# A change to a kernel

A Trainium2 kernel in raw Bass. Each change is traced through the code before it is run; then its result is given, and at the end why.

## The inputs

From the reference program:

~~~python
kernel_name = 'mk_vit_tower_cls_d1_tok_img4096_r4_efc593'
~~~

The reference program's inputs, by name, type and shape:

~~~text
x: float32 [64, 128, 64, 2]
cls_tok: float32 [1, 1, 1024]
L0_tok_log_dt: float32 [128]
L0_tok_B: float32 [128, 64, 2]
L0_tok_inv_A_real: float32 [128, 64]
L0_tok_A_imag: float32 [128, 64]
L0_attn_w_down: float32 [128, 1024]
L0_attn_b_down: float32 [128]
L0_attn_w_up: float32 [1024, 128]
L0_attn_b_up: float32 [1024]
L0_attn_gate1: float32 []
L0_attn_hy_in_w: float32 [552, 128]
L0_attn_hy_conv_w: float32 [288, 1, 7]
L0_attn_hy_conv_b: float32 [288]
L0_attn_hy_dt_bias: float32 [4]
L0_attn_hy_A_log: float32 [4]
L0_attn_hy_D: float32 [4]
L0_attn_hy_fcD_w: float32 [4, 256]
L0_attn_hy_norm_w: float32 [256]
L0_attn_hy_out_w: float32 [128, 256]
L0_ffn_base_W: float32 [1024, 1024]
L0_ffn_base_b: float32 [1024]
L0_ffn_router_W: float32 [15, 1024]
L0_ffn_router_b: float32 [15]
L0_ffn_A: float32 [8, 16, 1024]
L0_ffn_B: float32 [8, 1024, 16]
L0_ffn_expert_map: int32 [15]
~~~

## The kernel

This version passes the check below. Parts that the changes do not touch are left out, as marked.

~~~python
from contextlib import ExitStack
import numpy as np
import concourse.bass as bass
from concourse import mybir
F32 = mybir.dt.float32
F32R = mybir.dt.float32r
I32 = mybir.dt.int32
ALU = mybir.AluOpType
ACT = mybir.ActivationFunctionType
AX = mybir.AxisListType
P = 128
PI = float(np.pi)
# ... lines 13 to 17 left out
class Step:
    def __init__(self, sem, per, unit=1):
        self.sem, self.per, self.unit = sem, per, unit
    def after(self, eng, n, j=None):
# ... lines 22 to 24 left out
        eng.wait_ge(self.sem, (n * self.per + j) * self.unit)
def build(nc, x, cls_tok, log_dt, tok_B, inv_A_real, A_imag, w_down, b_down, w_up, b_up, gate1, in_w,
          conv_w, conv_b, dt_bias, A_log, hy_D, fcD_w, norm_w, out_w, base_W, base_b, router_W, router_b,
          lora_A, lora_B, expert_map, out, pairs=64):
    CS, NHT, NST, _ = x.shape
    DM, HID = w_down.shape
    KC = HID // P
    DIN = out_w.shape[1]
    NH = A_log.shape[0]
    HD = DIN // NH
    DST = (conv_w.shape[0] - DIN) // 2
    TAPS = conv_w.shape[2]
    NE, RK, _ = lora_A.shape
# ... lines 38 to 44 left out
    TILES = pairs + 1
    CLS = pairs
    with ExitStack() as keep:
        def sb(name, shape, dt=F32, ctx=None):
            return (ctx or keep).enter_context(nc.sbuf_tensor(name, shape, dt))
        def sem(name):
            return keep.enter_context(nc.semaphore(name))
# ... lines 52 to 77 left out
        w_lo = sb("w_lo", [P, KC, FW], F32R)
        wdT = sb("wdT", [P, KC, DM])
        wu_hi = sb("wu_hi", [P, HID], F32R)
# ... lines 81 to 89 stand in the diff
        earlier = sb("earlier", [P, P], F32R)
        later = sb("later", [P, P], F32R)
        m_lt = sb("m_lt", [P, CS])
# ... lines 93 to 98 left out
        cw = sb("cw", [P, 2, TAPS])
        cb = sb("cb", [P, 2])
        cwb = sb("cwb", [P, TAPS])
        TP, TJR, TSR = slice(0, 16), slice(16, 32), slice(32, 35)
        TQ, TJI, TSI = slice(35, 51), slice(51, 67), slice(67, 70)
# ... lines 104 to 110 left out
        U = sb("U", [P, 2, 2, P])
# ... lines 112 to 128 left out
        banks = [keep.enter_context(nc.psum_tensor(f"bank{i}", [P, 512], F32)) for i in range(5)]
# ... lines 130 to 132 left out
        NS = len(stage)
# ... lines 134 to 137 left out
        for n, (kind, _) in enumerate(pieces):
            count[n % NS] += 16 * (NE if kind == "b" else 1)
            loaded.append(count[n % NS])
        def weight_job(n, g):
# ... lines 142 to 144 left out
            src = [stage[n % NS][0:rows, (4 * g + k) * P:(4 * g + k + 1) * P] for k in range(4)]
# ... lines 146 to 150 left out
            hi, lo = (wu_hi, wu_lo) if kind == "u" else (lb_hi, lb_lo)
            hi, lo = (w[:, 512 * g:512 * g + 512].rearrange("p (a b) -> p a b", a=4) for w in (hi, lo))
# ... lines 153 to 164 left out
        def angles(dve, c):
            hs = slice(c * HCH, (c + 1) * HCH)
            every = [P, HCH, NL]
            dve.tensor_tensor(frac[:, :, :], lsp[:, :].unsqueeze(1).broadcast_to(every),
                              omt[:, hs].unsqueeze(2).broadcast_to(every), ALU.mult).then_inc(s_near, 1)
# ... lines 170 to 172 left out
            dve.scalar_tensor_tensor(frac[:, :, :], fall[:, :, :], ROUND, frac[:, :, :], ALU.subtract,
                                     ALU.subtract).then_inc(s_turn, 1)
            dve.wait_ge(s_turn, 2 * c + 1)
            dve.tensor_tensor(fall[:, :, :], lst[:, :].unsqueeze(1).broadcast_to(every),
                              sig[:, hs].unsqueeze(2).broadcast_to(every), ALU.mult).then_inc(s_turn, 1)
# ... lines 178 to 189 left out
        def values(dve, c):
# ... lines 191 to 193 left out
            dve.tensor_tensor(both, both, fall[:, :, :].unsqueeze(2).broadcast_to([P, HCH, 2, NL]), ALU.mult).then_inc(s_vals, 1)
        def products(pool, c):
# ... lines 196 to 208 left out
            TT(Vi, rb, ia, ALU.subtract).then_inc(s_tab, 1)
# ... lines 210 to 213 left out
        with ExitStack() as tmp:
            def ts(name, shape, dt=F32):
                return sb(name, shape, dt, tmp)
            inw_s = ts("inw_s", [P, 4, P])
            bc_s = ts("bc_s", [P, P])
            dt_s = ts("dt_s", [2 * NH, P])
# ... lines 220 to 245 left out
            def tsem(name):
                return tmp.enter_context(nc.semaphore(name))
            s_small = tsem("s_small")
            s_first, s_tables, s_onehot = tsem("s_first"), tsem("s_tables"), tsem("s_onehot")
            s_pool, s_dve, s_act = tsem("s_pool"), tsem("s_dve"), tsem("s_act")
            s_zero, s_masks, s_consts = tsem("s_zero"), tsem("s_masks"), tsem("s_consts")
            s_bias, s_sel = tsem("s_bias"), tsem("s_sel")
# ... lines 253 to 262 stand in the diff
            for g in range(2):
# ... lines 264 to 269 stand in the diff
            def _(sp):
                def small(dst, src):
                    sp.dma_start(dst, src).then_inc(s_small, 16)
                sp.dma_start(ldt[:, :], log_dt.unsqueeze(0).broadcast_to([P, NHT])).then_inc(s_first, 16)
# ... lines 274 to 280 left out
                small(inw_s[:, :, :], in_w[0:4 * P, :].rearrange("(a p) d -> p a d", p=P))
                small(dt_s[:, :], in_w[2 * DIN + 2 * DST:2 * DIN + 2 * DST + 2 * NH, :])
# ... lines 283 to 314 left out
            def _(pool):
# ... lines 316 to 366 left out
            def _(pe):
                pe.wait_ge(s_masks, 1)
                pe.wait_ge(s_dup, 4)
                for k in range(4):
                    ins = pe.transpose(banks[7][:, k * P:(k + 1) * P], dup[:, k, :, :].rearrange("p a b -> p (a b)"),
# ... lines 372 to 374 left out
                for k, (src, m, _, lo, _, n) in enumerate(jobs):
                    if n >= 0:
# ... lines 377 to 382 stand in the diff
            @block.scalar
            def _(act):
# ... lines 385 to 390 left out
                act.activation(v["t1"][:, :], banks[7][:, P:2 * P], ACT.Exp).then_inc(s_exps, 1)
# ... lines 392 to 406 left out
                for k, (src, m, dst, lo, scale, n) in enumerate(jobs):
                    act.wait_ge(s_first_wt, k + 1)
                    cols = banks[k % RING][:, 0:len(src) * m].rearrange("p (a b) -> p a b", b=m)
                    act.activation(dst, cols, ACT.Copy, scale=scale).then_inc(s_first_hi, 1)
            @block.vector
            def _(dve):
# ... lines 413 to 430 left out
                for k, src in enumerate((ai_s[:, :], ar_s[:, :], b_s[:, :, 0], b_s[:, :, 1])):
                    dve.tensor_copy(dup[:, k, :, :], src.unsqueeze(2).broadcast_to([P, NST, 2])).then_inc(s_dup, 1)
# ... lines 433 to 503 left out
                put("Gr", TT(V["Gr"], V["Gr"], V["Gi"], ALU.subtract))
# ... lines 505 to 512 left out
                STT(V["be"], V["t1"], evc2m[:, 0:1], V["be"], ALU.mult, ALU.add).then_inc(s_albe, 1)
                after("al")
                values(dve, 0)
# ... lines 516 to 521 stand in the diff
                link(dve.reciprocal(al1[:, :], gate[:, :]))
                link(TS(be1[:, :], al1[:, :], -1.0, 1.0, ALU.mult, ALU.add))
                link(TS(al1[:, :], al1[:, :], 1.0, None, ALU.add))
        T2 = sb("T2", [P, HID])
        XM = sb("XM", [P, P])
        carried = nc.dram_tensor("carried", (TILES, P, HID + P), F32, kind="Internal").ap()
# ... lines 528 to 535 stand in the diff
        ST1 = sb("ST1", [P, 2, 6])
        CX = sb("CX", [P, 2, 4, CS])
        CB = sb("CB", [P, 2, CS])
# ... lines 539 to 543 left out
        RF = sb("RF", [P, 2, 2 * NH, CS], F32R)
        RB = sb("RB", [P, 2, 2 * NH, CS], F32R)
        AS = sb("AS", [P, 2, 2, 2, NH], F32R)
# ... lines 547 to 550 left out
        EX = sb("EX", [P, 2 * NH, CS])
# ... lines 552 to 566 left out
        bO = banks[0:3]
        bR = banks[2]
        SPLIT = (0, C1, C2, HID)
        RH, RL = HC, HC + P
        HT = slice(HC + FW - HID, HC + FW - HID + P)
        bK = banks[3]
        bT = banks[4]
        bX, bY, bZ = banks[5], banks[6], banks[7]
        FC0 = 2 * CS
# ... lines 576 to 584 stand in the diff
                   rt=1, sm=NSM, se=1, hw=1, trh=1, hwe=1, hwl=1, o=3, fin=4)
        S = {}
        for n, c in per.items():
            c, unit = c if isinstance(c, tuple) else (c, 1)
# ... lines 589 to 593 left out
        def wait_carry(eng, t, p):
            if not (isinstance(t, int) and t < 0):
                eng.wait_ge(carry[p], (t - p) * 16 + 32)
        def wait_stored(eng, t, p):
            if not (isinstance(t, int) and t < 0):
                eng.wait_ge(stored[p], (t - p) * 16 + 32)
        def inc(ins, name):
            ins.then_inc(S[name].sem, S[name].unit)
        def wait(eng, n, **at):
            for name, j in at.items():
                S[name].after(eng, n, j)
        def apart(eng):
            eng.nop(nofuse=True)
# ... lines 607 to 634 left out
        with nc.Block() as block:
            @block.sync
            def _(sp):
                def body(i, p):
# ... lines 639 to 642 left out
                    if isinstance(i, int) and i == CLS:
                        wait(sp, i - 2, xh1=1)
                        wait_carry(sp, i - 2, p)
                        sp.dma_start(T[:, p, :], cls_tok[0].broadcast_to([P, HID])).then_inc(S["cls_in"].sem, 16)
                    if active(i, 5, TILES):
                        store(i - 5, 1 - p)
                    if active(i, 3, TILES):
                        src = at(carried, i - 3)
# ... lines 651 to 657 left out
                    if active(i, 0, TILES):
                        dst = at(carried, i)
                        wait(sp, i, gelu=1)
                        apart(sp)
                        sp.dma_start(dst[:, HID:HID + P], U[:, p, 0, :]).then_inc(carry[p], 16)
                        wait(sp, i, tt=1)
                        apart(sp)
# ... lines 665 to 667 left out
                    if isinstance(i, int) and i == CHUNKS - 2:
# ... lines 669 to 671 left out
                        if n > NS:
                            sp.wait_ge(s_wt, 2 * (n - NS))
                        load(sp, n)
# ... lines 675 to 681 stand in the diff
                    tb = tables[t] if isinstance(t, int) else tables[bass.ds(t, 1)].rearrange("a f b k -> (a f) b k")
                    sp.dma_start(TB[:, p, :, :], tb).then_inc(x_in[p], 16)
                    for b in range(2):
                        h = t * 2 + b
                        src = x[:, h, :, :].rearrange("c n r -> c (n r)") if isinstance(t, int) \
                            else x[:, bass.ds(h, 1), :, :].rearrange("c a n r -> c (a n r)")
                        sp.dma_start(XI[CS * b:CS * (b + 1), p, :], src).then_inc(x_in[p], 16)
                def store(t, p):
                    wait(sp, t, fin=4)
                    apart(sp)
                    if isinstance(t, int) and t == CLS:
                        sp.dma_start(out[:, 0, :], HB[0:CS, p, :]).then_inc(stored[p], 16)
                        return
                    for b in range(2):
                        row = t * 2 + b + 1
                        dst = out[:, row, :] if isinstance(t, int) else out[:, bass.ds(row, 1), :].rearrange("c a d -> c (a d)")
# ... lines 698 to 702 left out
            def _(pool):
                def body(i, p):
                    A, A1, D = active(i, 0, CLS), active(i, 0, TILES), active(i, 4, TILES)
                    H, G = active(i, 1, TILES + 2), active(i, 2, TILES + 2)
# ... lines 707 to 710 left out
                    def swap():
                        if A:
                            wait_x(pool, i, p)
                            wait(pool, i - 1, xt=1)
                            apart(pool)
                            xi = XI[:, p, :].rearrange("p (n r) -> p n r", r=2)
                            inc(pool.tensor_copy(XSW[:, :, :], xi[:, :, ::-1]), "xswap")
                    def kernel_q():
                        if A:
                            wait_x(pool, i, p)
                            wait(pool, i - 1, vsum=1)
                            inc(pool.tensor_tensor(V2[:, :, :, :], TB[:, p, :, TQ].unsqueeze(2).broadcast_to([P, 2, 16, 16]),
                                                   TB[:, p, :, TJI].unsqueeze(3).broadcast_to([P, 2, 16, 16]), ALU.mult), "v2")
                    def shift_imag():
# ... lines 725 to 738 stand in the diff
                            wait(pool, r - 1, ns=1)
                            dtB = SP16["dt"][:, 1, :, :].unsqueeze(3).broadcast_to([P, 2, NH, CS])
                            inc(pool.tensor_tensor(NB[:, :, :].rearrange("p (a h) t -> p a h t", a=2),
                                                   GB[:, :, :].unsqueeze(2).broadcast_to([P, 2, NH, CS]), dtB, ALU.mult), "nb")
                    def skip():
                        if G:
                            wait(pool, r, xse=1, dd=1)
                            wait(pool, r - 1, yn=2, tyn=1)
                            inc(pool.tensor_tensor(XD[:, :, :], v3(XS[:, :], HD),
                                                   DD[:, :].unsqueeze(2).broadcast_to([P, 2 * NH, HD]), ALU.mult), "xd")
# ... lines 749 to 758 left out
                    def deviation_1():
                        if A1:
                            wait(pool, i, rs1=1)
                            wait(pool, i - 1, tt=1)
                            apart(pool)
                            inc(pool.tensor_scalar(SD1[:, :], RS1[:, :], 1.0, 1.0, ALU.mult, ALU.add), "sd1")
                    def carry_h():
                        if A1:
# ... lines 767 to 772 stand in the diff
                            wait(pool, td - 1, xh2=1)
                            inc(pool.tensor_tensor(RS2[:, :], VE2[:, :], half_neg[:, 0:1], ALU.pow), "rs2")
                    def decays_back(part):
                        if H:
                            wait(pool, q, asp=2)
                            wait(pool, r, seg=1)
                            inc(pool.tensor_tensor(RB[:, part, :, :], m_gt[:, :].unsqueeze(1).broadcast_to([P, 2 * NH, CS]),
                                                   decays(1, part), ALU.mult), "rb")
                    def add_bc(s):
                        if H:
                            wait(pool, q, cbm=s)
                            if s > 1:
                                wait(pool, q, cbc=s - 1)
                            inc(pool.tensor_tensor(CB[:, :, s:CS], CB[:, :, s:CS], CM[:, s % 3, :, 0:CS - s], ALU.add), "cbc")
                    if isinstance(i, int) and i < LOOP_FROM:
# ... lines 788 to 796 stand in the diff
                        carry_h()
                        add_bc(1)
# ... lines 799 to 805 left out
                        decays_back(1)
                        table_products()
# ... lines 808 to 817 stand in the diff
                        root_1()
                        root_2()
# ... lines 820 to 825 left out
                        decays_back(1)
                        carry_h()
# ... lines 828 to 836 stand in the diff
                        add_bc(1)
                        add_bc(2)
# ... lines 839 to 849 left out
            def _(act):
                def copy(dst, src, name, scale=1.0):
                    inc(act.activation(dst, src, ACT.Copy, scale=scale), name)
                def body(i, p):
                    A, A1 = active(i, 0, CLS), active(i, 0, TILES)
                    D, E = active(i, 4, TILES), active(i, 5, TILES)
                    H, G = active(i, 1, TILES + 2), active(i, 2, TILES + 2)
# ... lines 857 to 866 left out
                    def weight_hi(j):
                        job = job_at(i, j)
                        if job:
                            k, src, m, hi, lo = job
                            act.wait_ge(s_wt, k + 1)
                            cols = RING2[k % 2][:, 0:4 * m].rearrange("p (a b) -> p a b", b=m)
                            act.activation(hi, cols, ACT.Copy).then_inc(s_hi, 1)
                    def conv_first(c):
                        if H:
                            wait(act, q, pin=1 if c < 2 else 3)
                            wait(act, q - 1, trx=1, gram=1)
                            if c < 2:
                                src = bX[:, :].rearrange("p (c g t) -> p c g t", c=2, g=4)[:, c]
                                inc(act.activation(CX[:, c], src, ACT.Identity, bias=cb[:, c:c + 1],
                                                   scale=cw[:, c, TAPS - 1:TAPS]), "conv0")
                            else:
                                src = bY[:, 0:2 * CS].rearrange("p (g t) -> p g t", g=2)
                                inc(act.activation(CB[:, :, :], src, ACT.Identity, bias=cbb[:, 0:1],
                                                   scale=cwb[:, TAPS - 1:TAPS]), "conv0")
                    def keep_bc():
                        if H:
                            wait(act, q, pin=3)
                            wait(act, q - 1, cbm=TAPS - 1)
                            copy(CR[:, :, :], bY[:, 0:2 * CS].rearrange("p (g t) -> p g t", g=2), "conv0")
                    def scale_bc(s):
                        if H:
                            wait(act, q, conv0=4)
                            if s > 3:
                                wait(act, q, cbc=s - 3)
                            else:
                                wait(act, q - 1, cbc=TAPS - 1)
# ... lines 898 to 913 left out
                    def gated_hi():
                        if D:
                            wait(act, td, gt=1)
                            wait(act, td - 1, up=2)
                            copy(GTS[:, 0, :], GT[:, :], "gth")
# ... lines 919 to 926 stand in the diff
                            wait(act, r - 1, xd=1)
                            copy(XS[:, :], bX[:, :], "xse")
# ... lines 929 to 932 left out
                    def keep_h(b, h):
                        if A:
                            wait(act, i, km=b + 1)
                            wait(act, i - 2, xh1=1)
                            wait_carry(act, i - 2, p)
                            copy(T[CS * b:CS * (b + 1), p, HALF * h:HALF * (h + 1)], bK[CS * h:CS * (h + 1), :], "hev")
# ... lines 939 to 951 left out
                    def keep_y():
                        if G:
                            wait(act, r, tyn=1, mm=1)
                            wait(act, r - 1, outp=1)
                            copy(YT[:, :, :].rearrange("p a b -> p (a b)"), bZ[:, :], "yte")
                    def keep_w():
                        if E:
                            wait(act, te, trh=1)
                            wait(act, te - 1, o=3)
                            copy(HWS[:, 0, :], bR[:, HT], "hwe", scale=2.0)
                    def exp_dt():
# ... lines 963 to 968 stand in the diff
                            wait(act, r, yz=1)
                            inc(act.activation(v3(SZ[:, :], DIN), zd[:, :, 0:DIN], ACT.Silu), "sz")
                    def keep_turned(g):
                        if A1:
                            wait(act, i, tr1=g + 1)
                            wait(act, i - 1, down=1)
                            copy(XHT[:, 4 * g:4 * g + 4, :], v3(bT[:, :], P), "xte")
                    def silu_x():
                        if H:
                            wait(act, q, conv=NCONV)
                            cx = CX[:, :, :, :].rearrange("p a b c -> p (a b c)")
                            inc(act.activation(cx, cx, ACT.Silu), "xs")
                    def silu_bc(k):
                        if H:
                            wait(act, q, cbc=TAPS - 1)
                            wait(act, r, gram=1)
                            n, a = slice(32 * (k // 2) + 64 * (k % 2), 32 * (k // 2) + 64 * (k % 2) + DST), k % 2
                            inc(act.activation((BT, CT)[k // 2][:, P * a:P * (a + 1)],
                                               CB[n, :, :].rearrange("p b c -> p (b c)"), ACT.Silu), "xs")
                    def split_hi(g):
                        if D:
                            wait(act, td, tr2=g + 1)
                            wait(act, td - 2, o=3)
                            copy(XHI[:, p, 4 * g:4 * g + 4, :], v3(bT[:, :], P), "xhi")
                    def gelu():
                        if A1:
                            wait(act, i, down=1)
                            wait(act, i - 2, pin=3)
                            wait_carry(act, i - 2, p)
                            inc(act.activation(U[:, p, 0, :], bK[:, 0:P], ACT.Gelu, bias=bdn[:, 0:1]), "gelu")
                    if isinstance(i, int) and i < LOOP_FROM:
                        weight_hi(0)
                        weight_hi(1)
# ... lines 1002 to 1007 stand in the diff
                        weight_hi(5)
                        squares(0)
# ... lines 1010 to 1044 left out
                        silu_bc(3)
                        split_hi(1)
                        gelu()
# ... lines 1048 to 1053 stand in the diff
                        conv_first(0)
                        conv_first(1)
                        norm_y(0)
# ... lines 1057 to 1082 left out
                        silu_bc(1)
                        silu_bc(2)
                        silu_bc(3)
# ... lines 1086 to 1091 stand in the diff
                        keep_h(0, 0)
                        keep_h(0, 1)
                        squares(0)
# ... lines 1095 to 1129 left out
            def _(dve):
                TT, TS, STT = dve.tensor_tensor, dve.tensor_scalar, dve.scalar_tensor_tensor
                def body(i, p):
                    A, A1 = active(i, 0, CLS), active(i, 0, TILES)
                    D, E = active(i, 4, TILES), active(i, 5, TILES)
                    H, G = active(i, 1, TILES + 2), active(i, 2, TILES + 2)
# ... lines 1136 to 1144 left out
                    def weight_lo(j):
                        job = job_at(i, j)
                        if job:
                            k, src, m, hi, lo = job
                            dve.wait_ge(s_hi, k + 1)
                            cols = RING2[k % 2][:, 0:4 * m].rearrange("p (a b) -> p a b", b=m)
                            TT(lo, cols, hi.bitcast(F32), ALU.subtract).then_inc(s_lo, 1)
                    def conv(s, c):
                        if H:
                            if s == 1:
                                wait(dve, q, conv0=2)
                            else:
                                wait(dve, q, conv=2 * (s - 2) + c + 1)
                            src = bX[:, :].rearrange("p (c g t) -> p c g t", c=2, g=4)[:, c]
# ... lines 1159 to 1161 left out
                    def softplus(j):
# ... lines 1163 to 1165 left out
                        if j > 0:
                            wait(dve, q, dtc=j)
                        if j == 0:
                            wait(dve, q, conv0=4)
# ... lines 1170 to 1172 left out
                        elif j == 1:
                            wait(dve, q - 1, edt=1)
                            ins = STT(f["a"], f["x"], -1.0, f["x"], ALU.mult, ALU.min)
                        elif j == 2:
                            wait(dve, q, edt=1)
# ... lines 1178 to 1193 left out
                        elif j == 12:
                            ins = TT(f["aa"], f["dt"],
                                     negA[:, :].unsqueeze(1).unsqueeze(1).broadcast_to([P, 2, 2, NH]), ALU.mult)
                        inc(ins, "dtc")
                    def kernel_p():
                        if A:
                            wait_x(dve, i, p)
                            wait(dve, i - 1, km=2)
                            inc(TT(VB[:, :, :, :], TB[:, p, :, TP].unsqueeze(2).broadcast_to([P, 2, 16, 16]),
                                   TB[:, p, :, TJR].unsqueeze(3).broadcast_to([P, 2, 16, 16]), ALU.mult), "v1")
                    def kernel_sum():
                        if A:
                            wait(dve, i, v2=1, v1=1)
                            inc(TT(VB[:, :, :, :], VB[:, :, :, :], V2[:, :, :, :], ALU.add), "vsum")
                    def shift_real():
# ... lines 1209 to 1215 stand in the diff
                            wait(dve, i, wi=1, wr=1)
                            inc(TT(W[:, :, 1:4, :], W[:, :, 1:4, :], WI[:, :, :, :], ALU.add), "wsum")
                    def gram(d):
                        if G:
                            wait(dve, r, gram=1)
                            wait(dve, r - 1, nb=1, nf=1)
                            gr = bY[:, 0:2 * CS].rearrange("p (a c) -> p a c", a=2)
                            if d == 0:
                                ins = TT(GF[:, :, 1:CS], gr[:, :, 0:CS - 1],
                                         m_lt[:, 1:CS].unsqueeze(1).broadcast_to([P, 2, CS - 1]), ALU.mult)
                            else:
                                ins = TT(GB[:, :, 0:CS - 1], gr[:, :, 1:CS],
                                         m_gt[:, 0:CS - 1].unsqueeze(1).broadcast_to([P, 2, CS - 1]), ALU.mult)
                            inc(ins, "g4")
                    def skip_scale():
                        if G:
                            wait(dve, r, gram=1)
# ... lines 1233 to 1235 left out
                    def gram_forth():
                        if G:
                            wait(dve, r, g4=2)
                            wait(dve, r - 1, outp=1, mm=1)
# ... lines 1240 to 1255 left out
                    def times_z():
                        if G:
                            wait(dve, r, y1=1, sz=1)
# ... lines 1259 to 1272 left out
                    def layer_out():
                        if G:
                            wait(dve, r, outp=1)
                            wait(dve, r - 1, pin=3)
                            inc(dve.tensor_copy(U[:, p, 1, :], bY[:, 0:P]), "u2")
# ... lines 1278 to 1309 left out
                    def stats_1(j):
                        if not A1:
                            return
                        if j < 2:
                            if isinstance(i, int) and i == CLS:
                                dve.wait_ge(S["cls_in"].sem, 16)
# ... lines 1316 to 1335 left out
                    def gated_b():
                        if D:
                            wait(dve, td, xms=1)
# ... lines 1339 to 1371 left out
                    def decays_forth(part):
                        if H:
                            wait(dve, q, asp=part + 1)
# ... lines 1375 to 1377 left out
                    def split_decays(part):
                        if H:
                            if part == 0:
                                wait(dve, q, dtc=NDT)
                                wait(dve, r, rb=2, rf=2)
                                inc(dve.tensor_copy(AS[:, 0], SP16["aa"][:, :, :, :]), "asp")
                            else:
                                wait(dve, q, asp=1)
# ... lines 1386 to 1633 left out
            def _(pe):
                mm, tr = pe.matmul, pe.transpose
                def body(i, p):
                    A, A1 = active(i, 0, CLS), active(i, 0, TILES)
# ... lines 1638 to 1644 stand in the diff
                                mm(bO[1][:, :], up_sel[:, :], biases[:, 0:512], start=True, stop=True)
                    def weight_turn(j):
                        job = job_at(i, j)
                        if job:
                            k, src, m, hi, lo = job
# ... lines 1650 to 1653 left out
                            for c, a in enumerate(src):
                                ins = tr(RING2[k % 2][:, c * m:(c + 1) * m], a, ident[0:m, 0:m])
                            ins.then_inc(s_wt, 1)
                    def weights_made():
                        if isinstance(i, int) and i == JOBS_END:
# ... lines 1659 to 1694 left out
                    def up(h):
                        if D:
                            if h == 0:
                                bT_free(UP)
                            else:
                                if A:
                                    wait(pe, i, hev=4)
                                else:
                                    wait(pe, min(i - 1, CLS), gelu=1)
# ... lines 1704 to 1729 left out
                    def bT_free(user):
                        if user == TURN_D:
                            wait(pe, min(i, CLS) if isinstance(i, int) else i, xte=2)
# ... lines 1733 to 1737 left out
                        else:
                            wait(pe, td - 1, xlo=2)
                            wait(pe, min(i - 1, CLS) if isinstance(i, int) else i - 1, xte=2)
# ... lines 1741 to 1747 stand in the diff
                                ins = mm(bK[:, 256 * s:256 * (s + 1)], W[:, b, 2 * s:2 * s + 2, :].rearrange("p a c -> p (a c)"),
                                         VB[:, b, :, :].rearrange("p a c -> p (a c)"), start=True, stop=True)
                            inc(ins, "km")
                    def down():
                        if A1:
                            wait(pe, i, xte=2)
                            if A:
# ... lines 1755 to 1757 left out
                            for k in range(KC):
                                ins = mm(bK[:, 0:P], wdT[:, k, :], XHT[:, k, :], start=(k == 0), stop=(k == KC - 1))
                            inc(ins, "down")
                    def turn_x():
                        if A:
                            wait_x(pe, i, p)
                            wait(pe, i, xswap=1)
                            wait(pe, i - 1, gelu=1)
                            tr(bK[:, 0:P], XI[:, p, :], ident[:, :])
# ... lines 1767 to 1776 stand in the diff
                            wait(pe, min(q, TILES - 1) if isinstance(i, int) else q, gelu=1)
                            wait(pe, r, u2=1)
                            wait(pe, td, gt=1)
                            for a in range(2):
                                ins = mm(bY[BCP * a:BCP * (a + 1), 0:2 * CS], wbc[:, :], U[:, 1 - p, a, :], start=True, stop=True)
                            inc(ins, "pin")
                    def project_z():
                        if H:
                            wait(pe, min(q, TILES - 1) if isinstance(i, int) else q, gelu=1)
# ... lines 1786 to 1796 stand in the diff
                            for a in range(2):
                                for c in range(2):
                                    ins = tr(bX[:, (2 * a + c) * P:(2 * a + c + 1) * P],
                                             CX[:, c, 2 * a:2 * a + 2, :].rearrange("p g t -> p (g t)"), ident[:, :])
                            inc(ins, "trx")
                    def grams():
                        if G:
                            wait(pe, r, dtc=1, xs=5, conv=NCONV, sz=1)
                            for a in range(2):
                                for c in range(2):
                                    mm(bY[:, FC0 + NH * a:FC0 + NH * (a + 1)],
# ... lines 1808 to 1815 left out
                    def decay_sums():
                        if G:
                            wait(pe, r, rf=2, rb=2, sz=1)
# ... lines 1819 to 1824 left out
                    def mix():
                        if G:
                            wait(pe, r, mm=1, xse=1)
# ... lines 1828 to 2020 left out
def kernel(**inputs):
# ... lines 2022 to 2031 left out
    steps, rows, states, _ = inputs["x"].shape
# ... lines 2033 to 2037 left out
~~~

## The check

Each version is built for the chip and then run in the instruction-level simulator with its race detector on. The run must end, and the outputs must be finite and agree with the reference within bounds. A version can fail by a data race, a semaphore race, a deadlock, NaN or inf, wrong values, a read of memory that it has not written, or a refusal by the build. The simulator fills memory that was never written with NaN and refuses most reads of bytes that still belong to an earlier tile.

## Change 1, to the kernel above

~~~diff
--- before.py
+++ after.py
@@ -81,9 +81,13 @@
         wu_lo = sb("wu_lo", [P, HID], F32R)
         lb_hi = sb("lb_hi", [P, HID], F32R)
         lb_lo = sb("lb_lo", [P, HID], F32R)
-        wx = sb("wx", [P, DIN])
+        wx_hi = sb("wx_hi", [P, DIN], F32R)
+        wx_lo = sb("wx_lo", [P, DIN], F32R)
+        UH = sb("UH", [P, 2, P], F32R)
+        UL = sb("UL", [P, 2, P], F32R)
         wbc = sb("wbc", [P, BCP])
-        wz = sb("wz", [P, DIN + 2 * NH])
+        wz_hi = sb("wz_hi", [P, DIN + 2 * NH], F32R)
+        wz_lo = sb("wz_lo", [P, DIN + 2 * NH], F32R)
         fcT = sb("fcT", [P, 2, NH])
         owT = sb("owT", [P, 2, DM])
         ident = sb("ident", [P, P])
@@ -253,10 +257,10 @@
             s_dup, s_par, s_tdt, s_exps = tsem("s_dup"), tsem("s_par"), tsem("s_tdt"), tsem("s_exps")
             s_sg, s_om, s_trig = tsem("s_sg"), tsem("s_om"), tsem("s_trig")
             s_albe, s_chain, s_first_wt, s_first_hi = tsem("s_albe"), tsem("s_chain"), tsem("s_first_wt"), tsem("s_first_hi")
-            jobs = [([inw_s[:, 2, :], inw_s[:, 3, :]], P, wx[:, :].rearrange("p (a b) -> p a b", a=2), None, 1.0, -1),
-                    ([inw_s[:, 0, :], inw_s[:, 1, :]], P, wz[:, 0:DIN].rearrange("p (a b) -> p a b", a=2), None, 1.0, -1),
+            jobs = [([inw_s[:, 2, :], inw_s[:, 3, :]], P, wx_hi[:, :].rearrange("p (a b) -> p a b", a=2), wx_lo[:, :].rearrange("p (a b) -> p a b", a=2), 1.0, -1),
+                    ([inw_s[:, 0, :], inw_s[:, 1, :]], P, wz_hi[:, 0:DIN].rearrange("p (a b) -> p a b", a=2), wz_lo[:, 0:DIN].rearrange("p (a b) -> p a b", a=2), 1.0, -1),
                     ([bc_s[0:BCP, :]], BCP, wbc[:, 0:BCP].unsqueeze(1), None, 1.0, -1),
-                    ([dt_s[:, :]], 2 * NH, wz[:, DIN:DIN + 2 * NH].unsqueeze(1), None, 1.0, -1),
+                    ([dt_s[:, :]], 2 * NH, wz_hi[:, DIN:DIN + 2 * NH].unsqueeze(1), wz_lo[:, DIN:DIN + 2 * NH].unsqueeze(1), 1.0, -1),
                     ([fc_s[:, 0:P], fc_s[:, P:DIN]], NH, fcT[:, :, :], None, 1.0, -1),
                     ([ow_s[:, 0:P]], P, owT[:, 0:1, :], None, nw[:, 0:1], -1),
                     ([ow_s[:, P:DIN]], P, owT[:, 1:2, :], None, nw[:, 1:2], -1)]
@@ -264,6 +268,8 @@
                 src, m, dst, _ = weight_job(0, g)
                 jobs.append((src, m, dst, None, 1.0, 0))
             RING, SMALL_JOBS = 4, 7
+            SPLIT_JOBS = [k for k, job in enumerate(jobs) if job[3] is not None]
+            s_first_lo = tsem("s_first_lo")
             NSMALL = 29
             block = tmp.enter_context(nc.Block())
             @block.sync
@@ -377,6 +383,7 @@
                         pe.wait_ge(s_ld[n % NS], loaded[n])
                     if k >= RING:
                         pe.wait_ge(s_first_hi, k - RING + 1)
+                        pe.wait_ge(s_first_lo, len([j for j in SPLIT_JOBS if j <= k - RING]))
                     for c, a in enumerate(src):
                         ins = pe.transpose(banks[k % RING][:, c * m:(c + 1) * m], a, ident[0:m, 0:m])
                     ins.then_inc(s_first_wt, 1)
@@ -516,6 +523,11 @@
                 dve.wait_ge(s_bias, 1)
                 for lo in (slice(32, 64), slice(96, P)):
                     TT(biases[lo, :], bias_s[lo, :], biases[lo, :].bitcast(F32), ALU.subtract)
+                for k in SPLIT_JOBS:
+                    src, m, hi, lo, _, _ = jobs[k]
+                    dve.wait_ge(s_first_hi, k + 1)
+                    cols = banks[k % RING][:, 0:len(src) * m].rearrange("p (a b) -> p a b", b=m)
+                    TT(lo, cols, hi.bitcast(F32), ALU.subtract).then_inc(s_first_lo, 1)
                 dve.wait_ge(s_exps, 3)
                 link(TS(negA[:, :], alog[:, :], -1.0, None, ALU.mult))
                 link(TS(gate[:, :], gt0[:, :], 1.0, None, ALU.add))
@@ -528,8 +540,8 @@
         H0 = sb("H0", [P, HID])
         XHT = sb("XHT", [P, KC, P])
         XSW = sb("XSW", [P, NST, 2])
-        XTC = sb("XTC", [P, 2, 2, CS])
-        W = sb("W", [P, 2, 4, CS])
+        W = sb("W", [P, 2, 5, CS])
+        XR, XJ = W[:, :, 0, :], W[:, :, 4, :]
         WI = sb("WI", [P, 2, 3, CS])
         VB = sb("VB", [P, 2, 16, 16])
         V2 = sb("V2", [P, 2, 16, 16])
@@ -576,9 +588,9 @@
         ZW, Z0 = DIN + 2 * NH, 512 - CS * 4 - 2 * NH
         zd = bXYZ[:, 512 + Z0:512 + Z0 + 2 * ZW].rearrange("p (a k) -> p a k", k=ZW)
         NCONV, NDT, NSM = 2 * (TAPS - 1), 13, 8
-        per = dict(cls_in=(1, 16), xswap=1, xt=1, xtc=1, wr=1, wi=2, wsum=1, v1=1, v2=1, vsum=1,
+        per = dict(cls_in=(1, 16), xswap=1, xt=1, xtc=1, wr=1, wi=1, wsum=1, v1=1, v2=1, vsum=1,
                    km=2, hev=4, st1=4, rs1=1, sd1=1, nm1=1, xh1=1, tt=1, tr1=2, xte=2, down=1, gelu=1,
-                   pin=3, xms=1, conv0=4, conv=NCONV, cbm=TAPS - 1, cbc=TAPS - 1, dtc=NDT, asp=2, edt=1, xs=5, sz=1, trx=1, gram=1, xse=1,
+                   pin=3, uh=1, ul=1, xms=1, conv0=4, conv=NCONV, cbm=TAPS - 1, cbc=TAPS - 1, dtc=NDT, asp=2, edt=1, xs=5, sz=1, trx=1, gram=1, xse=1,
                    rf=2, rb=2, seg=1, ex=1, g4=2, dd=1, nf=1, nb=1, ns=1, mm=1, xd=1, yy=1, y1=1, yz=1, sq=2,
                    ms=1, rs=1, yn=2, tyn=1, yte=1, outp=1, u2=1, gt=1, gth=1, gtl=1,
                    fetched=(2, 16), up=2, h1=2, st2=4, rs2=1, nm2=1, xh2=1, tr2=2, xhi=2, xlo=2,
@@ -675,7 +687,7 @@
                 def at(dram, t):
                     return dram[t] if isinstance(t, int) else dram[bass.ds(t, 1)].rearrange("a f k -> (a f) k")
                 def load_x(t, p):
-                    wait(sp, t - 2, xt=1, xswap=1, v1=1, wr=1, v2=1, wi=2)
+                    wait(sp, t - 2, xt=1, xswap=1, v1=1, wr=1, v2=1, wi=1)
                     apart(sp)
                     if isinstance(t, int) and t <= CHUNKS:
                         sp.wait_ge(s_kept, 16 * (2 * t // HCH + 1))
@@ -725,14 +737,8 @@
                         if A:
                             wait(pool, i, xtc=1)
                             wait(pool, i - 1, wsum=1)
-                            inc(pool.tensor_tensor(WI[:, :, :, :], XTC[:, 1, :, :].unsqueeze(2).broadcast_to([P, 2, 3, CS]),
+                            inc(pool.tensor_tensor(WI[:, :, :, :], XJ.unsqueeze(2).broadcast_to([P, 2, 3, CS]),
                                                    TB[:, p, :, TSI].unsqueeze(3).broadcast_to([P, 2, 3, CS]), ALU.mult), "wi")
-                    def shift_none():
-                        if A:
-                            wait(pool, i, xtc=1)
-                            wait(pool, i - 1, km=2)
-                            apart(pool)
-                            inc(pool.tensor_copy(W[:, :, 0, :], XTC[:, 0, :, :]), "wi")
                     def gram_back():
                         if G:
                             wait(pool, r, g4=2)
@@ -767,6 +773,11 @@
                             wait(pool, i, sd1=1, nm1=1, xh1=1)
                             apart(pool)
                             inc(pool.tensor_scalar(T[:, p, :], T[:, p, :], SD1[:, 0:1], NM1[:, 0:1], ALU.mult, ALU.add), "tt")
+                    def input_lo():
+                        if H:
+                            wait(pool, q, uh=1)
+                            apart(pool)
+                            inc(pool.tensor_tensor(UL[:, :, :], U[:, 1 - p, :, :], UH[:, :, :].bitcast(F32), ALU.subtract), "ul")
                     def root_2():
                         if D:
                             wait(pool, td, st2=4)
@@ -788,9 +799,9 @@
                         gram_back()
                         swap()
                         kernel_q()
+                        input_lo()
                         skip()
                         shift_imag()
-                        shift_none()
                         root_y()
                         root_1()
                         deviation_1()
@@ -808,10 +819,10 @@
                     elif isinstance(i, int) and i >= LOOP_TO:
                         swap()
                         kernel_q()
+                        input_lo()
                         gram_back()
                         skip()
                         shift_imag()
-                        shift_none()
                         root_y()
                         add_bc(1)
                         add_bc(2)
@@ -828,9 +839,9 @@
                     else:
                         swap()
                         kernel_q()
+                        input_lo()
                         gram_back()
                         shift_imag()
-                        shift_none()
                         skip()
                         root_y()
                         root_1()
@@ -919,8 +930,8 @@
                     def keep_x():
                         if A:
                             wait(act, i, xt=1)
-                            wait(act, i - 1, wr=1, wi=2)
-                            copy(XTC[:, :, :, :].rearrange("p a b c -> p (a b c)"), bK[:, 0:256], "xtc")
+                            wait(act, i - 1, wr=1, wi=1, km=2)
+                            copy(W[:, :, 0:5:4, :].rearrange("p b a c -> p a b c"), bK[:, 0:256].rearrange("p (a b c) -> p a b c", a=2, b=2), "xtc")
                     def keep_xs():
                         if G:
                             wait(act, r, trx=1)
@@ -963,6 +974,12 @@
                         if H:
                             wait(act, q, dtc=2)
                             inc(act.activation(SP16["u"][:, :, :, :], SP16["a"][:, :, :, :], ACT.Exp), "edt")
+                    def input_hi():
+                        if H:
+                            wait(act, min(q, TILES - 1) if isinstance(i, int) else q, gelu=1)
+                            wait(act, r - 1, u2=1)
+                            wait(act, r, pin=3)
+                            copy(UH[:, :, :], U[:, 1 - p, :, :], "uh")
                     def silu_z():
                         if H:
                             wait(act, q, pin=3, dtc=1)
@@ -1002,6 +1019,7 @@
                         exp_decays()
                         weight_hi(2)
                         keep_xs()
+                        input_hi()
                         keep_x()
                         weight_hi(3)
                         weight_hi(4)
@@ -1048,6 +1066,7 @@
                     elif isinstance(i, int) and i >= LOOP_TO:
                         exp_decays()
                         keep_xs()
+                        input_hi()
                         keep_x()
                         squares(0)
                         squares(1)
@@ -1086,6 +1105,7 @@
                         split_hi(1)
                         gelu()
                     else:
+                        input_hi()
                         keep_x()
                         exp_decays()
                         keep_xs()
@@ -1209,7 +1229,7 @@
                         if A:
                             wait(dve, i, xtc=1)
                             wait(dve, i - 1, km=2)
-                            inc(TT(W[:, :, 1:4, :], XTC[:, 0, :, :].unsqueeze(2).broadcast_to([P, 2, 3, CS]),
+                            inc(TT(W[:, :, 1:4, :], XR.unsqueeze(2).broadcast_to([P, 2, 3, CS]),
                                    TB[:, p, :, TSR].unsqueeze(3).broadcast_to([P, 2, 3, CS]), ALU.mult), "wr")
                     def shift_sum():
                         if A:
@@ -1638,7 +1658,7 @@
                     D, E = active(i, 4, TILES), active(i, 5, TILES)
                     H, G = active(i, 1, TILES + 2), active(i, 2, TILES + 2)
                     q, r, td, te = i - 1, i - 2, i - 4, i - 5
-                    u = U[:, 1 - p, :, :].rearrange("p a t -> p (a t)")
+                    u_hi, u_lo = (t[:, :, :].rearrange("p a t -> p (a t)") for t in (UH, UL))
                     def warm(n):
                         if isinstance(i, int) and i <= JOBS_END:
                             for _ in range(4):
@@ -1741,7 +1761,7 @@
                     def s4d(b):
                         if A:
                             if b == 0:
-                                wait(pe, i, xtc=1, wsum=1, wi=2, vsum=1)
+                                wait(pe, i, xtc=1, wsum=1, vsum=1)
                             else:
                                 wait(pe, i, hev=2)
                             for s in range(2):
@@ -1767,10 +1787,13 @@
                             inc(tr(bK[:, P:2 * P], XSW[:, :, :].rearrange("p n r -> p (n r)"), ident[:, :]), "xt")
                     def project_x():
                         if H:
-                            u_ready()
+                            wait(pe, q, ul=1)
                             wait(pe, r, y1=1)
                             for c in range(2):
-                                ins = mm(bX[:, 256 * c:256 * (c + 1)], wx[:, P * c:P * (c + 1)], u, start=True, stop=True)
+                                xc, wc = bX[:, 256 * c:256 * (c + 1)], slice(P * c, P * (c + 1))
+                                mm(xc, wx_hi[:, wc], u_hi, start=True, stop=False)
+                                mm(xc, wx_hi[:, wc], u_lo, start=False, stop=False)
+                                ins = mm(xc, wx_lo[:, wc], u_hi, start=False, stop=True)
                             inc(ins, "pin")
                     def project_bc():
                         if H:
@@ -1786,11 +1809,10 @@
                             wait(pe, r, yte=1, u2=1)
                             wait(pe, td, gt=1)
                             for a in range(2):
-                                ins = mm(zd[:, a, :], U[:, 1 - p, a, :], wz[:, :], start=True, stop=True)
+                                mm(zd[:, a, :], UH[:, a, :], wz_hi[:, :], start=True, stop=False)
+                                mm(zd[:, a, :], UH[:, a, :], wz_lo[:, :], start=False, stop=False)
+                                ins = mm(zd[:, a, :], UL[:, a, :], wz_hi[:, :], start=False, stop=True)
                             inc(ins, "pin")
-                    def u_ready():
-                        wait(pe, min(q, TILES - 1) if isinstance(i, int) else q, gelu=1)
-                        wait(pe, r - 1, u2=1)
                     def turn_xs():
                         if G:
                             wait(pe, r, xs=1, conv=NCONV)
~~~

### Trace

**Step 1. The hunks in order.**
- 81: `wx` and `wz` become F32R pairs `wx_hi/wx_lo` and `wz_hi/wz_lo`. New F32R `UH` and `UL` are [P, 2, P].
- 253/264: jobs 0, 1 and 3 gain a lo operand. `SPLIT_JOBS` and `s_first_lo` are new.
- 377: PE waits on `s_first_lo` from job RING on.
- 516: DVE forms the three lo weights from `banks[k % RING]`.
- 528: `XTC` goes. `W` has 5 slots; `XR` is slot 0 and `XJ` is slot 4.
- 576, 675: `wi` goes from 2 to 1; `uh` and `ul` are added; `load_x` waits `wi=1`.
- 725–828: `shift_none` and its three calls go. `input_lo` (Pool) is added with three calls.
- 919: `keep_x` writes W slots 0 and 4 and also waits `km=2`.
- 963–1086: `input_hi` (ACT) with three calls.
- 1209, 1638, 1741: `XR` in `wr`; `u_hi, u_lo`; `s4d` drops `wi=2`.
- 1767, 1786: three-term F32R matmuls in `project_x` and `project_z`; `u_ready` goes.

**Step 2. Which setup jobs split, and do the waits count right?** Jobs 0, 1 and 3 have a non-None fourth field; the weight jobs append `None`. So `SPLIT_JOBS = [0, 1, 3]`. PE at k=4 waits `s_first_lo` ≥ 1 (j ≤ 0), at k=5 ≥ 2, at k=6 ≥ 2 (job 2 has no lo), at k=7 and after ≥ 3. Bank 0 is rewritten only after DVE has read job 0, bank 1 after job 1, bank 3 after job 3. Only DVE increments `s_first_lo`, in loop order, so no foreign increment meets a wait. ACT and DVE do not read one bank together: DVE first waits `s_first_hi` ≥ k+1, which ACT gives on finishing that bank. The page on PSUM names two engines on one bank and quadrant as a collision, and these two waits keep it away.

**Step 3. Can the late DVE position deadlock setup?** PE at k=4 now waits for DVE to pass `values(dve, 0)` and `s_bias`. The printed part of the ACT block ends with the job loop, and PE's with its job loop, so their other work precedes it. The split for job 3 needs `s_first_hi` ≥ 4, which needs PE jobs 0–3 only; those need no lo. `wait_ge(s_exps, 3)` stands after the split, and ACT's visible exps precede its jobs. The left-out DVE waits cannot be seen; no printed one depends on job 4 or later.

**Step 4. Operands of the split.** `TT(lo, cols, hi.bitcast(F32), ALU.subtract)` has one PSUM input and one SBUF input. For job 3, `unsqueeze(1)` gives [P, 1, 2·NH] and `cols` has the same shape. Columns 0:DIN and DIN:DIN+2NH cover all of `wz_hi` and `wz_lo`; `wx` is covered by job 0. Every byte of these weights is written before the main block.

**Step 5. Does the new `keep_x` put data in the right slots?** The source is `bK[:, 0:256]` as (a b c) with a=2, b=2, c=CS=64. The target `W[:, :, 0:5:4, :]` is (p, b, {0, 4}, c), turned to (p, a, b, c). So a=0, formerly `XTC[:, 0]`, goes to slot 0 of each b, and a=1 to slot 4. `XR` and `XJ` read exactly these. `s4d` reads `2*s:2*s+2` for s=0, 1, slots 0–3, so slot 4 never enters the product.

**Step 6. W hazards after `shift_none` is gone.** Slot 0 is read by `wr` and by `km`; slot 4 by `wi`. For tile i, `keep_x` waits `wr=1, wi=1, km=2` of i-1, all readers. Forward, `wr` and `wi` wait `xtc`; `s4d(0)` waits `xtc`, `wsum`, `vsum`. `wsum` itself waits `wi=1, wr=1`. Does `km=2` of i-1 stall ACT on itself? `keep_h` in body i-1 already waits `km=b+1`, so it was met. DVE writing slots 1–3 while Pool reads slot 4 touches disjoint bytes. With `wi=1` per tile, `load_x` waits the only Pool reader of `TSI`.

**Step 7. UH and UL, first trips.** At i=1, q=0, r=-1: `input_hi` waits `gelu` of 0, issued by ACT in body 0, and the negative indices need no wait. It copies both halves of `U[:, 1-p]`. Half 1 has had no `u2` yet, but the former `project_x` read that same whole slice, and `project_bc` still does; the code that fills it first is left out. `input_lo` waits `uh` of 0, and `project_x` waits `ul` of 0.

**Step 8. Middle trip, reuse of the single buffers.** At i=10, q=9, r=8: `input_hi` waits `pin=3` of 8, so PE finished every read of UH and UL for tile 8. Pool's read of UH for 8 came before `ul` of 8, which PE waited for before that `pin`. `input_lo` waits `uh` of 9 and inherits this. U itself: `gelu` of 10 waits `pin=3` of 8, whose PE wait on `ul` covers the ACT and Pool reads made in body 9. `layer_out` in body 10 writes `U[:, p, 1]` after `outp` of 8, which also follows `ul` of 8. The u2 that body 10 reads is of r-1=7, waited for.

**Step 9. `project_z` reads UH and UL without waiting for `ul`. Is it ordered?** `conv_first` needs `pin=1` to read bX, so the first `pin` of a tile is that of `project_x`; `project_z` follows it in PE's queue behind the `ul` wait.

**Step 10. Cycle through the new chain?** `project_x(q)` needs Pool `input_lo` and ACT `input_hi`. In the loop, `input_hi` comes first and waits only body i-1 work. In the prologue it follows `weight_hi(2)` and `keep_xs`, and Pool runs `gram_back` first. `project_x` already waits `y1` of r, which needs the mix, hence `trx`, `xse` and the grams; these stand before it on PE. At i=1 G is off, so only `weight_hi(2)` could matter; PE's call order there is left out. Where a job and G coexist, the same order was already forced through `xse`. In the tail `input_lo` follows only `swap` and `kernel_q`.

**Step 11. Accumulation groups.** bX is one bank with c=0 and c=1 halves; each group's three matmuls are consecutive with `start` on the first, so c=1's clear comes after c=0 has stopped. With DIN=256 and NH=4, if so, zd a=0 occupies bank Y columns 248:512 and a=1 bank Z 0:264, each in one bank. The page on PSUM says a clear removes bits, not data, so the bc results in Y survive. The hi·hi, hi·lo and lo·hi terms match the product apart from lo·lo.

**Step 12. Last trips and space.** For q ≥ TILES the gelu index clamps to TILES-1 as in `project_z`. Growth is about 3.5 KiB per partition; the total cannot be formed. Other uses of the removed names would lie in left-out lines; none is printed.

**Step 13. Weighing.** No printed line shows a fault. The riskiest access is `project_z` reading UH/UL, closed by `wait(pe, q, ul=1)` in `project_x` ahead of it; next is `input_hi` overwriting UH, closed by `wait(act, r, pin=3)`. Residual risk is space and the unseen prologue order on PE. The forecast is a pass.

Verdict before the run: it passes the check (chance of passing: 82 in 100).

### Result

The version passed the check.

## Why change 1 passed

A near version failed with a data race:

~~~text
RaceCondition: Single-core race (core 0)
READ(U) without proper synchronization with prior op WRITE(U) which is Activation instruction #172, but this READ is only synchronized with Activation instructions through #171.
Prior Instruction I-3127 : ACT Activation wait:S[carry_odd]>=32 out=[dt.float32@U_set+256:[[512, 128], [1, 128]]] in=[dt.float32@bank3_set:[[512, 128], [1, 128]], dt.float32@lone_set+14:[[48, 128], [1, 1]], 1, 0] func=ActivationFunctionType.Gelu  update:S[gelu]++1
Current Instruction I-3135 : ACT Activation wait:S[pin]>=9 out=[dt.float32r@UH_set:[[256, 128], [1, 256]]] in=[dt.float32@U_set+256:[[512, 128], [1, 256]], 0, 1, 0] func=ActivationFunctionType.Copy  update:S[uh]++1
~~~

From that version to this one:

~~~diff
--- before.py
+++ after.py
@@ -977,4 +977,5 @@
                     def input_hi():
                         if H:
+                            wait(act, min(q, TILES - 1) if isinstance(i, int) else q, gelu=1)
                             wait(act, r - 1, u2=1)
                             wait(act, r, pin=3)
~~~

The easiest break is on ACT itself: `gelu` writes `U[:, p, 0, :]` in body i-1, and the new `input_hi` reads `U[:, 1 - p, :, :]` in body i, on the same queue. Program order does not make the write visible. `wait(act, min(q, TILES - 1) if isinstance(i, int) else q, gelu=1)` does.

The near version lacked just that line. In its message I-3127 writes `U_set+256` and raises `S[gelu]`. I-3135 reads the same bytes under only `S[pin]>=9`. That is tile 2's third `pin`, so i=4 and q=3. `carry_odd>=32` fits the gelu of tile 3. The other two waits in `input_hi` concern r and r-1, so neither covers it; ordering reached only Activation #171, and the gelu is #172.

The message supplies the rule that ACT's own order does not synchronize this READ with its own write; here this semaphore does. The Trainium skill's VectorE page reports stale same-engine reads, including a ScalarE accumulator output used as the next `scale`; this exact pair on a chip is not run.

Overwrites are held by `pin=3` of r for `UH`, and `project_x` and `project_z` by `wait(pe, q, ul=1)`. In W, `wr=1, wi=1, km=2` of i-1 clear all readers.

The trace in hindsight. The forecast was right. Step 7 decided it: it cites the `gelu` wait in `input_hi`, but as one index among others, without asking whether ACT's own order would have sufficed. Step 13 ranks `project_z` and the overwrite of UH as riskiest and leaves out that pair, so the main risk was closed without being named.

Step 10 is false in "only `weight_hi(2)` could matter": `weight_hi(0)` and `weight_hi(1)` also stand before `input_hi()` in that branch, and so does `exp_decays()`, whose guard is not printed.

Steps 3, 7, 10 and 12 rested on left-out lines: the other DVE waits, what first fills half 1 of U, PE's call order, and the space total. The pass settles these for the simulator and build.

To carry over. When a change adds an ACT instruction that reads what an earlier ACT instruction wrote, look for a wait on the writer's own semaphore; waits on older tiles or on other engines' steps need not cover it.
